# A change to a kernel

A Trainium2 kernel in Tile for eight cores. Each change is traced through the code before it is run; then its result is given, and at the end why.

## The inputs

From the reference program:

~~~python
kernel_name = 'mk_adj_ffn_d1_adj_r2_41131b'
~~~

The reference program's inputs, by name, type and shape, before any split over the cores:

~~~text
x: bfloat16 [1354, 256]
adj: bfloat16 [1354, 1354]
L0_gnn_W_sa: bfloat16 [256, 256]
L0_gnn_a_sa: bfloat16 [1, 512]
L0_gnn_W_gcnb: bfloat16 [256, 256]
L0_gnn_b_gcnb: bfloat16 [256]
L0_gnn_Wa: bfloat16 [1, 512]
L0_gnn_ba: bfloat16 [1]
L0_gnn_Wb: bfloat16 [1, 512]
L0_gnn_bb: bfloat16 [1]
L0_ffn_gate_w: bfloat16 [256, 16]
L0_ffn_routing_bias: bfloat16 [16]
L0_ffn_w1: bfloat16 [16, 256, 1365]
L0_ffn_w2: bfloat16 [16, 256, 1365]
L0_ffn_w3: bfloat16 [16, 1365, 256]
L0_ffn_sw1: bfloat16 [256, 1365]
L0_ffn_sw2: bfloat16 [256, 1365]
L0_ffn_sw3: bfloat16 [1365, 256]
~~~

## The kernel

This version passes the check below. Parts that the changes do not touch are left out, as marked.

~~~python
import concourse.bass as bass
from concourse import mybir
from concourse.masks import make_identity
BF = mybir.dt.bfloat16
F32 = mybir.dt.float32
ALU = mybir.AluOpType
ACT = mybir.ActivationFunctionType
AX = mybir.AxisListType
N, D, H, E = 1354, 256, 1365, 16
NT, LAST = 11, 74
OWN, HALF = 170, 85
HT = [128] * 10 + [85]
S, HS, NP, BIG, DUM = 256, 128, 5, 16384.0, 1360
TAB = DUM + S
FL = 340
PL = 256 + 16 + 4
U32, I32 = mybir.dt.uint32, mybir.dt.int32
ET = mybir.EngineType
def input_shard_spec():
    return {}
def kernel(tc, ins, outs):
    nc = tc.nc
    out = outs[0]
    x, adj = ins["x"], ins["adj"]
    with tc.sbuf_pool(name="const", bufs=1) as cp, \
# ... lines 26 to 33 stand in the diff
        xo = cp.tile([HALF, 2, D], BF, name="xo")
        nc.scalar.dma_start(out=xo[:], in_=x[bass.ds(start, OWN), :].rearrange("(h p) d -> p h d", p=HALF))
        ao = cp.tile([HALF, 2, N], BF, name="ao")
        nc.scalar.dma_start(out=ao[:], in_=adj[bass.ds(start, OWN), :].rearrange("(h p) d -> p h d", p=HALF))
        wsa = cp.tile([128, 2, D], BF, name="wsa")
        nc.scalar.dma_start(out=wsa[:], in_=ins["L0_gnn_W_sa"].rearrange("(k p) d -> p k d", p=128))
        prow = cp.tile([12, 128], BF, name="prow")
        for i, nm in enumerate(("L0_gnn_a_sa", "L0_gnn_Wa", "L0_gnn_Wb")):
            nc.sync.dma_start(out=prow[4 * i:4 * i + 4, :], in_=ins[nm].rearrange("o (k p) -> (o k) p", p=128))
        wgc = cp.tile([128, 2, D], BF, name="wgc")
        nc.sync.dma_start(out=wgc[:], in_=ins["L0_gnn_W_gcnb"].rearrange("(k p) d -> p k d", p=128))
        bgc = cp.tile([HALF, D], BF, name="bgc")
        nc.sync.dma_start(out=bgc[:], in_=ins["L0_gnn_b_gcnb"].rearrange("(o d) -> o d", o=1).to_broadcast([HALF, D]))
        bab = cp.tile([HALF, 2], BF, name="bab")
        nc.sync.dma_start(out=bab[:, 0:1], in_=ins["L0_gnn_ba"].rearrange("(o d) -> o d", o=1).to_broadcast([HALF, 1]))
        nc.sync.dma_start(out=bab[:, 1:2], in_=ins["L0_gnn_bb"].rearrange("(o d) -> o d", o=1).to_broadcast([HALF, 1]))
        gw = cp.tile([128, 2, E], BF, name="gw")
        nc.sync.dma_start(out=gw[:], in_=ins["L0_ffn_gate_w"].rearrange("(k p) e -> p k e", p=128))
        rb = cp.tile([HALF, E], BF, name="rb")
        nc.sync.dma_start(out=rb[:], in_=ins["L0_ffn_routing_bias"].rearrange("(o d) -> o d", o=1).to_broadcast([HALF, E]))
        ident = cp.tile([128, 128], BF, name="ident")
        make_identity(nc, ident[:])
        ident32 = cp.tile([128, 128], F32, name="ident32")
        mhalf = cp.tile([128, 13], F32, name="mhalf")
        nc.vector.memset(mhalf[:], -0.5)
        ones = cp.tile([128, 128], BF, name="ones")
        nc.vector.memset(ones[:], 1.0)
        wz = cp.tile([128, 512], BF, name="wz")
        nc.vector.memset(wz[:], 0.0)
        st = cp.tile([128, 13, 6], F32, name="st")
        nc.vector.memset(st[:], 1.0)
        W = []
        for j in range(4):
            W.append((wt.tile([128, 2, H], BF, name=f"w1_{j}"), wt.tile([128, 2, H], BF, name=f"w2_{j}"), wt.tile([128, 11, D], BF, name=f"w3_{j}")))
        W += W[0:2]
        def load_expert(j, e, behind=None):
# ... lines 70 to 78 left out
            if behind is not None:
                for d, b in zip(ds[:3], [behind] + ds):
                    tc.add_manual_dep(d.ins, b.ins.name, mybir.DependencyInfo(mybir.DependencyClass.Sync, mybir.DependencyReason.DATA), reason="rows first")
# ... lines 82 to 84 left out
        gp = tc.psum_pool(name="gp", bufs=1)
        man0 = tc.manual_schedule(engines={ET.PE, ET.DVE, ET.Activation, ET.Pool})
        with gp as gp, man0:
            rows = [128] * 10 + [LAST]
            idle = gp.tile([128, 512], F32, name="idle")
            def warm(n):
                for _ in range(n):
                    nc.tensor.matmul(idle[:], lhsT=ones[:], rhs=wz[:], start=True, stop=True)
            rr = cp.tile([128, 13], F32, name="rr")
            nbs = cp.tile([128, 13], F32, name="nbs")
            def norm_a(st, rr, lo, hi, p=128):
                n = hi - lo
                dd = wp.tile([128, 13], F32, tag="ln_d")
                vv = wp.tile([128, 13], F32, tag="ln_v")
                nc.vector.tensor_tensor(out=dd[:p, :n], in0=st[:p, lo:hi, 1], in1=st[:p, lo:hi, 4], op=ALU.subtract)
                nc.vector.tensor_tensor(out=vv[:p, :n], in0=st[:p, lo:hi, 2], in1=st[:p, lo:hi, 5], op=ALU.add)
                nc.vector.scalar_tensor_tensor(out=dd[:p, :n], in0=dd[:p, :n], scalar=64.0, in1=dd[:p, :n], op0=ALU.mult, op1=ALU.mult)
                nc.vector.tensor_tensor(out=vv[:p, :n], in0=vv[:p, :n], in1=dd[:p, :n], op=ALU.add)
                nc.vector.tensor_scalar(out=vv[:p, :n], in0=vv[:p, :n], scalar1=1.0 / D, scalar2=1e-5, op0=ALU.mult, op1=ALU.add)
                nc.gpsimd.tensor_tensor(out=rr[:p, lo:hi], in0=vv[:p, :n], in1=mhalf[:p, :n], op=ALU.pow)
            def norm_b(st, rr, nbs, lo, hi, p=128):
                n = hi - lo
                sm = wp.tile([128, 13], F32, tag="ln_s")
                nc.vector.tensor_tensor(out=sm[:p, :n], in0=st[:p, lo:hi, 1], in1=st[:p, lo:hi, 4], op=ALU.add)
                nc.vector.scalar_tensor_tensor(out=nbs[:p, lo:hi], in0=sm[:p, :n], scalar=-0.5, in1=rr[:p, lo:hi], op0=ALU.mult, op1=ALU.mult)
            def normalize(eng, out, src, k, r, rr=rr, nbs=nbs):
                if eng is nc.scalar:
                    nc.scalar.activation(out=out, in_=src, func=ACT.Identity, scale=rr[:r, k:k + 1], bias=nbs[:r, k:k + 1])
                else:
                    eng.tensor_scalar(out=out, in0=src, scalar1=rr[:r, k:k + 1], scalar2=nbs[:r, k:k + 1], op0=ALU.mult, op1=ALU.add)
            xn = cp.tile([128, NT, D], BF, name="xn")
            xno = cp.tile([HALF, 2, D], BF, name="xno")
            pv = gp.tile([128, 512], F32, name="pv")
            nc.vector.memset(pv[:, 0:32], 0.0)
            psr = pv[:, 16:32]
            pm = pv[:HALF, 64:128]
            xT0 = cp.tile([128, 2 * NT, 128], BF, name="xT0")
            def flip_x(g):
                pt = gp.tile([128, 8, 128], BF, tag="tr", bufs=3)
                n = 8 if g < 2 else 6
                for i in range(n):
                    k, q = divmod(8 * g + i, 2)
                    nc.tensor.transpose(pt[:, i, :rows[k]], xa[:rows[k], k, q * 128:(q + 1) * 128], ident[:rows[k], :rows[k]])
                nf = n if g < 2 else 4
                nc.scalar.copy(out=xT0[:, 8 * g:8 * g + nf, :], in_=pt[:, :nf, :])
                if g == 2:
                    nc.scalar.copy(out=xT0[:, 20:22, :LAST], in_=pt[:, 4:6, :LAST])
            aT = cp.tile([128, NT, OWN], BF, name="aT")
            def flip_a(ks, copy):
                pt = gp.tile([128, 5, 2, 86], BF, tag="tr", bufs=3)
                n, r = len(ks), rows[ks[0]]
                for k in ks:
                    for h in range(2):
# ... lines 138 to 150 stand in the diff
                        nc.tensor.matmul(psr[:rows[k], k:k + 1], lhsT=xT0[:, 2 * k + q, :rows[k]], rhs=vb[:, q, 1:2], start=(q == 0), stop=(q == 1))
# ... lines 152 to 249 stand in the diff
            nc.gpsimd.iota(gio[:], pattern=[[1, 8], [8, 3]], base=0, channel_multiplier=0, allow_small_or_imprecise_dtypes=True)
            g3 = cp.tile([128, 3], F32, name="g3")
            nc.vector.tensor_copy(out=g3[:], in_=gio[:, bass.ds(pid, 1), :].rearrange("p o j -> p (o j)"))
            eio = cp.tile([128, E], F32, name="eio")
            nc.gpsimd.iota(eio[:], pattern=[[1, E]], base=0, channel_multiplier=0, allow_small_or_imprecise_dtypes=True)
            eoh = cp.tile([128, 2, E], F32, name="eoh")
            nc.gpsimd.iota(eoh[:], pattern=[[-1, 2], [1, E]], base=0, channel_multiplier=0, allow_small_or_imprecise_dtypes=True)
            c2 = cp.tile([128, 1], F32, name="c2")
            nc.vector.tensor_scalar(out=c2[:], in0=g3[:, 0:1], scalar1=2.0, scalar2=None, op0=ALU.mult)
            nc.vector.tensor_scalar(out=ohs[:, 0:2, :], in0=eoh[:], scalar1=c2[:], scalar2=None, op0=ALU.is_equal)
            nc.vector.memset(offs[:, 0:2], BIG)
            iof = cp.tile([128, S], F32, name="iof")
            nc.gpsimd.iota(iof[:], pattern=[[1, S]], base=0, channel_multiplier=0, allow_small_or_imprecise_dtypes=True)
            iob = cp.tile([128, S], BF, name="iob")
            nc.vector.tensor_copy(out=iob[:], in_=iof[:])
            one16 = cp.tile([128, E], F32, name="one16")
            nc.vector.memset(one16[:], 1.0)
            ndum = cp.tile([HS, 2], F32, name="ndum")
            nc.gpsimd.iota(ndum[:], pattern=[[-HS, 2]], base=-DUM, channel_multiplier=-1, allow_small_or_imprecise_dtypes=True)
            onesm = cp.tile([HALF, 128], BF, name="onesm")
            nc.vector.memset(onesm[:], 1.0)
            um = cp.tile([HALF, 128], BF, name="um")
            nc.vector.memset(um[:], 1.0)
            nc.gpsimd.affine_select(out=um[:], in_=um[:], pattern=[[1, 128]], compare_op=ALU.is_gt, fill=0.0, base=0, channel_multiplier=-1)
            valid = cp.tile([HALF, 16], BF, name="valid")
# ... lines 275 to 280 stand in the diff
            nc.gpsimd.iota(auf[:, :, 1], pattern=[[0, 2]], base=0, channel_multiplier=1, allow_small_or_imprecise_dtypes=True)
            nc.vector.tensor_scalar(out=auf[:, :, 0], in0=auf[:, :, 0], scalar1=c2[:HALF], scalar2=None, op0=ALU.add)
            nc.vector.tensor_copy(out=mine[:, :, D + E:D + E + 2], in_=auf[:])
            nc.vector.memset(mine[:, :, D + E + 2:PL], 1.0)
            M = cp.tile([HALF, 17, E], BF, name="M")
            nc.vector.memset(M[:, 16, :], 0.0)
            tab = nc.dram_tensor("tab", [TAB, PL], BF)
# ... lines 288 to 303 stand in the diff
                    nc.tensor.matmul(pm[:, 2 * h:2 * h + 2], lhsT=(gT[:, k, hs] if k < 2 else xoT[:, k - 2, hs]), rhs=cols[:, 1:3].rearrange("p a b c -> p a (b c)")[:, :, k], start=(k == 0), stop=(k == 3))
# ... lines 305 to 324 stand in the diff
            pa = [gp.tile([HALF, D], F32, tag="tr", bufs=3, name="pa") for _ in range(2)]
            for h in range(2):
                for k in range(2):
                    nc.tensor.matmul(pa[h][:], lhsT=hT0[:, k, h * HALF:(h + 1) * HALF], rhs=wsa[:, k, :], start=(k == 0), stop=(k == 1))
            nc.vector.scalar_tensor_tensor(out=den[:], in0=eps[:], scalar=1e-5, in1=pm[:, 8:10], op0=ALU.mult, op1=ALU.add)
            nc.vector.reciprocal(out=den[:], in_=den[:])
            nc.vector.tensor_tensor(out=den[:], in0=den[:], in1=g[:, :, 0], op=ALU.mult)
# ... lines 332 to 350 stand in the diff
                nc.vector.bn_stats(out=st2[:, h, :], in_=y[:, h, :])
                pt = gp.tile([128, 2, HALF], F32, tag="tr", bufs=3)
# ... lines 353 to 389 stand in the diff
            every = cp.tile([HALF, 8, 2, PL], BF, name="every")
            with tc.collective(replica_groups=[list(range(8))], shared_outs=[every[:]], sems=1) as cc:
                (recv,) = cc.sems
                cc.remote_dma_broadcast_einops(every[:], mine[:], remote_sem=recv, repeat="R p h d -> S p R h d")
                cc.wait_inc(recv, 16, acquire=[every[:]])
            ev = every[:].rearrange("p r h d -> p (r h) d")
            nc.sync.dma_start(out=tab[0:DUM, :].rearrange("(s p) d -> p s d", p=HALF), in_=ev)
            def steps(gen, n=100):
                for _ in range(n):
                    if next(gen, True):
                        break
            def ffn_a(j, xt, n, fill=iter(()), per=0, hooks={}):
                w1, w2, w3 = W[j]
                hT = wp.tile([128, 11, S], BF, tag="hT")
                for t0 in range(0, 11, 2):
                    ts = list(range(t0, min(t0 + 2, 11)))
                    m, nt = HT[t0], len(ts)
                    pa = pp.tile([128, 2, S], F32, tag="a")
                    pb = pp.tile([128, 2, S], F32, tag="b")
                    for ps, wx in ((pa, w1), (pb, w2)):
                        for t in ts:
                            for k in range(2):
                                nc.tensor.matmul(ps[:m, t - t0, :n], lhsT=wx[:, k, t * 128:t * 128 + m], rhs=xt[:, k, :], start=(k == 0), stop=(k == 1))
                    sg = wp.tile([128, 2, S], F32, tag="sg", bufs=2)
                    nc.scalar.activation(out=sg[:m, :nt, :n], in_=pa[:m, :nt, :n], func=ACT.Silu)
                    nc.vector.tensor_tensor(out=hT[:m, t0:t0 + nt, :n], in0=sg[:m, :nt, :n], in1=pb[:m, :nt, :n], op=ALU.mult)
                    steps(fill, per)
                    hooks.get(t0 // 2, int)()
                return hT
            def ffn_b(j, hT, n, h):
                w3 = W[j][2]
                r = n // 2
                po = pp.tile([128, D], F32, tag="o")
                for t in range(11):
                    m = HT[t]
                    nc.tensor.matmul(po[:r], lhsT=hT[:m, t, h * r:(h + 1) * r], rhs=w3[:m, t, :], start=(t == 0), stop=(t == 10))
                return po
            yb = cp.tile([HALF, 2, D], BF, name="yb")
            hTs = ffn_a(0, xT, OWN)
            nc.vector.scalar_tensor_tensor(out=M[:, 0:16, :], in0=ev[:, :, D:D + E], scalar=0.0, in1=valid[:].unsqueeze(2).to_broadcast([HALF, 16, E]), op0=ALU.is_gt, op1=ALU.mult)
            prk = pp.tile([128, 17, E], F32, tag="tr")
            nc.tensor.matmul(prk[:].rearrange("p s e -> p (s e)"), lhsT=um[:], rhs=M[:].rearrange("p s e -> p (s e)"), start=True, stop=False)
            for s in range(16):
                nc.tensor.matmul(prk[:, s + 1:17, :], lhsT=onesm[:], rhs=M[:, s:s + 1, :].to_broadcast([HALF, 16 - s, E]), start=False, stop=(s == 15))
            Z = cp.tile([HALF, 16, E], F32, name="Z")
            nc.vector.scalar_tensor_tensor(out=Z[:], in0=prk[:HALF, 0:16, :], scalar=-BIG, in1=M[:, 0:16, :], op0=ALU.add, op1=ALU.mult)
            tot = cp.tile([128, E], F32, name="tot")
            nc.scalar.copy(out=tot[:], in_=prk[:, 16, :])
            eji = cp.tile([128, 4], I32, name="eji")
            def blocks():
                nb = cp.tile([128, E], F32, name="nb")
                nc.vector.tensor_scalar(out=nb[:], in0=tot[:], scalar1=1.0 / S, scalar2=0.5 - 0.5 / S, op0=ALU.mult, op1=ALU.add)
                yield
                nc.vector.tensor_scalar(out=nb[:], in0=nb[:], scalar1=8388608.0, scalar2=None, op0=ALU.add)
                yield
                nc.vector.tensor_scalar(out=nb[:], in0=nb[:], scalar1=-8388609.0, scalar2=0.0, op0=ALU.add, op1=ALU.max)
                yield
                incl = cp.tile([128, E], F32, name="incl")
                nc.vector.tensor_tensor_scan(out=incl[:], data0=one16[:], data1=nb[:], initial=0.0, op0=ALU.mult, op1=ALU.add)
# ... lines 449 to 453 left out
                lo = cp.tile([128, 3, E], F32, name="lo")
                g3b = g3[:].unsqueeze(2).to_broadcast([128, 3, E])
                nc.vector.tensor_tensor(out=lo[:], in0=incl[:].unsqueeze(1).to_broadcast([128, 3, E]), in1=g3b, op=ALU.is_gt)
                yield
                nc.vector.tensor_tensor(out=oh, in0=excl[:].unsqueeze(1).to_broadcast([128, 3, E]), in1=g3b, op=ALU.is_le)
                yield
                nc.vector.tensor_tensor(out=oh, in0=oh, in1=lo[:], op=ALU.mult)
                yield
                ej = cp.tile([128, 4], F32, name="ej")
                nc.vector.reduce_sum(out=ej[:, 3:4], in_=ohs[:, 4, :], axis=AX.X)
                yield
                nc.vector.tensor_tensor(out=lo[:], in0=oh, in1=eio[:].unsqueeze(1).to_broadcast([128, 3, E]), op=ALU.mult)
                yield
                nc.vector.reduce_sum(out=ej[:, 0:3], in_=lo[:], axis=AX.X)
# ... lines 468 to 471 left out
                nc.vector.tensor_tensor(out=lo[:], in0=oh, in1=excl[:].unsqueeze(1).to_broadcast([128, 3, E]), op=ALU.mult)
                yield
                nc.vector.reduce_sum(out=b0[:], in_=lo[:], axis=AX.X)
# ... lines 475 to 477 left out
                nc.vector.tensor_scalar(out=offs[:, 2:5], in0=b0[:], scalar1=float(S), scalar2=BIG - S, op0=ALU.mult, op1=ALU.add)
                yield
            pos = [dict() for _ in range(NP)]
            def pick(j, eng):
                zs = wp.tile([HALF, 16, E], F32, tag="zs")
                eng.tensor_tensor(out=zs[:], in0=Z[:], in1=ohs[:HALF, j:j + 1, :].to_broadcast([HALF, 16, E]), op=ALU.mult)
                return zs
            def act_onehot(out, nq):
                n = out.shape[-1]
                sq = wp.tile([HALF, S], F32, tag="sq")
                nc.scalar.activation(out=sq[:, :n], in_=iob[:HALF, 0:n], func=ACT.Square, bias=nq)
                nc.scalar.activation(out=out, in_=sq[:, :n], func=ACT.Relu, scale=-1.0, bias=one16[:HALF, 0:1])
            def rows(j, zs):
                q = wp.tile([HALF, 16], F32, tag="q")
                nc.vector.reduce_sum(out=q[:], in_=zs[:], axis=AX.X)
                yield
                nc.vector.tensor_scalar(out=q[:], in0=q[:], scalar1=offs[:HALF, j:j + 1], scalar2=None, op0=ALU.add)
                pos[j]["q"] = q
                yield
            def index(j, pr, c, fetch):
# ... lines 498 to 500 left out
                nc.vector.scalar_tensor_tensor(out=rid[:], in0=rs[:, :, c], scalar=float(HALF), in1=rs[:, :, c + 1], op0=ALU.mult, op1=ALU.add)
                dm = wp.tile([HS, 2], F32, tag="dm")
                nc.vector.scalar_tensor_tensor(out=dm[:], in0=rs[:, :, c + 2], scalar=-1.0, in1=ndum[:], op0=ALU.add, op1=ALU.mult)
                ri = wp.tile([HS, 2], I32, tag="ri", bufs=3)
                nc.vector.tensor_tensor(out=ri[:], in0=rid[:], in1=dm[:], op=ALU.add)
                pos[j].update(ri=ri, rs=rs)
                if fetch:
                    xg = wp.tile([HS, 2, PL], BF, tag="xg", bufs=3)
                    for h in range(2):
                        g = nc.gpsimd.indirect_dma_start(out=xg[:, h, :], out_offset=None, in_=tab[:, :], in_offset=bass.IndirectOffsetOnAxis(ap=ri[:, h:h + 1].bitcast(U32), axis=0))
                    pos[j].update(xg=xg, g=g)
            def onehot(j, zs, pool, act=0):
                if zs is None:
                    zs = pick(j, nc.vector)
                yield from rows(j, zs)
                q = pos[j]["q"]
                hh = wp.tile([HALF, 16, 2], F32, tag="hh")
                nc.vector.tensor_scalar(out=hh[:, :, 1], in0=q[:], scalar1=float(HS), scalar2=None, op0=ALU.is_ge)
                yield
                qi = wp.tile([HALF, 16], F32, tag="qi")
                nc.vector.scalar_tensor_tensor(out=qi[:], in0=hh[:, :, 1], scalar=-float(HS), in1=q[:], op0=ALU.mult, op1=ALU.add)
                A = wp.tile([HALF, 16, HS], BF, tag="A")
# ... lines 523 to 527 left out
                rb = wp.tile([HALF, 16, 2, 3], BF, tag="rb")
                nc.vector.tensor_tensor(out=rb[:], in0=ev[:, :, D + E:D + E + 3].unsqueeze(2).to_broadcast([HALF, 16, 2, 3]), in1=hh[:].unsqueeze(3).to_broadcast([HALF, 16, 2, 3]), op=ALU.mult)
                yield
                if act:
                    nq = wp.tile([HALF, 16], F32, tag="nq")
                    nc.vector.tensor_scalar(out=nq[:], in0=qi[:], scalar1=-1.0, scalar2=None, op0=ALU.mult)
# ... lines 534 to 538 left out
                pos[j].update(A=A, rb=rb, order=list(range(pool + act, 16)) + list(range(pool + act)))
            def locate(j):
                A, rb = pos[j]["A"], pos[j]["rb"]
                pr = pp.tile([HS, 2, 3], F32, tag="tr")
                for n, s in enumerate(pos[j]["order"]):
                    nc.tensor.matmul(pr[:].rearrange("p h c -> p (h c)"), lhsT=A[:, s, :], rhs=rb[:, s].rearrange("p h c -> p (h c)"), start=(n == 0), stop=(n == 15))
                index(j, pr, 0, True)
            def weights(j):
                w16 = pos[j]["xg"][:, :, D:D + E] if j else pos[j]["rs"][:, :, 0:E]
                wv = wp.tile([HS, 2, E], F32, tag="wv")
                nc.vector.tensor_tensor(out=wv[:], in0=w16, in1=ohs[:HS, j:j + 1, :].to_broadcast([HS, 2, E]), op=ALU.mult)
                ws = wp.tile([HS, 2], F32, tag="ws", bufs=3)
                nc.vector.reduce_sum(out=ws[:], in_=wv[:], axis=AX.X)
                pos[j].update(ws=ws, ys=wp.tile([HS, 2, D], BF, tag="ys", name="ys"))
            def flip(j):
                xg = pos[j]["xg"]
                xt = wp.tile([128, 2, S], BF, tag="xtg")
                for k, copy in enumerate((nc.vector.tensor_copy, nc.scalar.copy)):
                    pt = pp.tile([128, S], BF, tag="tr")
                    for h in range(2):
                        nc.tensor.transpose(pt[:, h * HS:(h + 1) * HS], xg[:, h, k * 128:(k + 1) * 128], ident[:HS, :HS])
                    copy(out=xt[:, k, :], in_=pt[:])
                return xt
            def put(j, h, po):
                ys, ri = pos[j]["ys"], pos[j]["ri"]
                nc.scalar.activation(out=ys[:, h, :], in_=po[:HS], func=ACT.Copy, scale=pos[j]["ws"][:, h:h + 1])
                d = nc.gpsimd.indirect_dma_start(out=acc[:, :], out_offset=bass.IndirectOffsetOnAxis(ap=ri[:, h:h + 1].bitcast(U32), axis=0), in_=ys[:, h, :], in_offset=None, compute_op=ALU.add)
                pos[j]["d%d" % h] = d
                if h:
                    tc.declare_no_dep(d.ins, pos[j]["d0"].ins, reason="disjoint rows")
            zs0 = pick(0, nc.vector)
            zs1 = pick(1, nc.gpsimd)
            steps(rows(0, zs0))
            pos_s = [ffn_b(0, hTs, OWN, 0)]
            q0 = pos[0]["q"]
            nq0 = cp.tile([HALF, 16], F32, name="nq0")
            nc.vector.tensor_scalar(out=nq0[:], in0=q0[:], scalar1=-1.0, scalar2=None, op0=ALU.mult)
            P = wp.tile([HALF, 16, S], BF, tag="P", bufs=1)
# ... lines 577 to 582 left out
            pos_s.append(ffn_b(0, hTs, OWN, 1))
            px = [pp.tile([128, S], F32, tag="tr", name="px") for _ in range(2)]
# ... lines 585 to 591 left out
            nc.scalar.copy(out=xt[:, 1, :], in_=px[1][:])
# ... lines 593 to 595 left out
            def own():
                for h in range(2):
                    nc.vector.tensor_tensor(out=yb[:, h, :], in0=pos_s[h][:HALF], in1=y[:, h, :], op=ALU.add)
                nc.sync.dma_start(out=acc[bass.ds(pid * OWN, OWN), :].rearrange("(h p) d -> p h d", p=HALF), in_=yb[:])
            pr = pp.tile([HS, 2, E + 3], F32, tag="tr")
            for h in range(2):
                for s in range(16):
                    nc.tensor.matmul(pr[:, h, :], lhsT=P[:, s, h * HS:(h + 1) * HS], rhs=ev[:, s, D:D + E + 3], start=(s == 0), stop=(s == 15))
# ... lines 604 to 640 left out
            with tc.collective(replica_groups=[list(range(8))], shared_outs=[parts[:], gat[:]], sems=2) as cc:
# ... lines 642 to 644 left out
                for n in (4, 2):
                    nc.vector.tensor_tensor(out=parts[:, 0:n, :], in0=parts[:, 0:n, :], in1=parts[:, n:2 * n, :], op=ALU.add)
                nc.vector.tensor_tensor(out=shard[:], in0=parts[:, 0, :], in1=parts[:, 1, :], op=ALU.add)
# ... lines 648 to 650 left out
            st = 169 * D
            nc.sync.dma_start(out=of[0:6 * st].rearrange("(r e) -> r e", r=6)[:, 0:127 * FL].rearrange("r (p f) -> p r f", f=FL), in_=gat[0:127, 0:6, :])
            nc.scalar.dma_start(out=of[6 * st:N * D].rearrange("(r p f) -> p r f", r=2, f=FL), in_=gat[:, 6:8, :])
            nc.sync.dma_start(out=of[0:6 * st].rearrange("(r e) -> r e", r=6)[:, 127 * FL:].unsqueeze(0), in_=gat[127:128, 0:6, 0:st - 127 * FL])
~~~

## The check

Each version is built for the chip and then run in the instruction-level simulator with its race detector on. The run must end, and the outputs must be finite and agree with the reference within bounds. A version can fail by a data race, a semaphore race, a deadlock, NaN or inf, wrong values, a read of memory that it has not written, or a refusal by the build. The simulator fills memory that was never written with NaN and refuses most reads of bytes that still belong to an earlier tile. Tile gives a tile its slot at its first write; tiles of one tag take their slots in the order in which the code first writes them, while other ready work may be reordered; a deadlock over slots is found when the kernel is built.

## Change 1, to the kernel above

~~~diff
--- before.py
+++ after.py
@@ -26,8 +26,8 @@
          tc.sbuf_pool(name="work", bufs=2) as wp, \
          tc.sbuf_pool(name="wts", bufs=1) as wt:
         xa = cp.tile([128, NT, D], BF, name="xa")
-        nc.sync.dma_start(out=xa[:, 0:6, :], in_=x[0:768, :].rearrange("(k p) d -> p k d", p=128))
-        nc.sync.dma_start(out=xa[:, 6:10, :], in_=x[768:1280, :].rearrange("(k p) d -> p k d", p=128))
+        nc.sync.dma_start(out=xa[:, 0:4, :], in_=x[0:512, :].rearrange("(k p) d -> p k d", p=128))
+        nc.sync.dma_start(out=xa[:, 4:10, :], in_=x[512:1280, :].rearrange("(k p) d -> p k d", p=128))
         nc.sync.dma_start(out=xa[:LAST, 10, :], in_=x[1280:N, :])
         pid = nc.partition_id()
         start = pid * 169 + pid // 7
@@ -138,13 +138,11 @@
                         nc.tensor.transpose(pt[:r, k - ks[0], h, :HALF], ao[:, h, k * 128:k * 128 + r], ident[:HALF, :HALF])
                 copy(out=aT[:r, ks[0]:ks[0] + n, :].rearrange("p k (h i) -> p k h i", h=2), in_=pt[:r, :n, :, :HALF])
             sr = cp.tile([128, NT], F32, name="sr")
-            s99 = cp.tile([128, NT], F32, name="s99")
             s01 = cp.tile([128, NT], F32, name="s01")
             def s_right(lo, hi):
                 nc.vector.tensor_tensor(out=sr[:, lo:hi], in0=psr[:, lo:hi], in1=rr[:, 2 + lo:2 + hi], op=ALU.mult)
                 nc.vector.scalar_tensor_tensor(out=sr[:, lo:hi], in0=nbs[:, 2 + lo:2 + hi], scalar=vs[:], in1=sr[:, lo:hi], op0=ALU.mult, op1=ALU.add)
-                nc.vector.tensor_scalar(out=s99[:, lo:hi], in0=sr[:, lo:hi], scalar1=0.99, scalar2=None, op0=ALU.mult)
-                nc.vector.tensor_scalar(out=s01[:, lo:hi], in0=sr[:, lo:hi], scalar1=-0.01, scalar2=None, op0=ALU.mult)
+                nc.vector.tensor_scalar(out=s01[:, lo:hi], in0=sr[:, lo:hi], scalar1=0.01, scalar2=None, op0=ALU.mult)
             def xv(lo, hi):
                 for k in range(lo, hi):
                     for q in range(2):
@@ -152,98 +150,21 @@
             un = cp.tile([128, NT, OWN], F32, name="un")
             ex = cp.tile([128, NT, OWN], BF, name="ex")
             eT = cp.tile([128, NT, OWN], BF, name="eT")
-            def relu_s(lo, hi):
+            def score(lo, hi):
                 for k in range(lo, hi):
                     r = rows[k]
-                    nc.vector.tensor_scalar(out=un[:r, k, :], in0=l99[:r], scalar1=s99[:r, k:k + 1], scalar2=0.0, op0=ALU.add, op1=ALU.max)
-                    nc.scalar.activation(out=ex[:r, k, :], in_=un[:r, k, :], func=ACT.Exp, scale=-1.0, bias=s01[:r, k:k + 1])
+                    nc.vector.tensor_scalar(out=un[:r, k, :], in0=l99[:r], scalar1=sr[:r, k:k + 1], scalar2=s01[:r, k:k + 1], op0=ALU.add, op1=ALU.max)
+            def expo(lo, hi):
+                r = rows[lo]
+                nc.scalar.activation(out=ex[:r, lo:hi, :], in_=un[:r, lo:hi, :], func=ACT.Exp, scale=-1.0)
             def mask(lo, hi):
                 r = rows[lo]
                 nc.vector.scalar_tensor_tensor(out=eT[:r, lo:hi, :], in0=aT[:r, lo:hi, :], scalar=0.0, in1=ex[:r, lo:hi, :], op0=ALU.not_equal, op1=ALU.mult)
             pag = gp.tile([128, 2, OWN], F32, name="pag")
             peg = gp.tile([128, 2, OWN], F32, name="peg")
-            def agg(dst, mat, q, lo, hi):
-                for k in range(lo, hi):
-                    nc.tensor.matmul(dst[:, q, :], lhsT=xn[:rows[k], k, q * 128:(q + 1) * 128], rhs=mat[:rows[k], k, :], start=(k == 0), stop=(k == NT - 1))
-            warm(8)
-            for k in range(3):
-                nc.vector.bn_stats(out=st[:, 2 + k, :], in_=xa[:, k, :])
-            flip_x(0)
-            for h in range(2):
-                nc.vector.bn_stats(out=st[:HALF, h, :], in_=xo[:, h, :])
-            for k in range(3, 6):
-                nc.vector.bn_stats(out=st[:, 2 + k, :], in_=xa[:, k, :])
-            flip_x(1)
-            norm_a(st, rr, 0, 8)
-            pvb = gp.tile([128, 12], BF, tag="tr", bufs=3)
-            nc.tensor.transpose(pvb[:], prow[:], ident[:12, :12])
-            cols = cp.tile([128, 3, 2, 2], BF, name="cols")
-            nc.scalar.copy(out=cols[:].rearrange("p a b c -> p (a b c)"), in_=pvb[:])
-            pw = gp.tile([128, 2, D], BF, tag="tr", bufs=3)
-            for k in range(2):
-                for q in range(2):
-                    nc.tensor.transpose(pw[:, q, k * 128:(k + 1) * 128], wsa[:, k, q * 128:(q + 1) * 128], ident[:])
-            wT = cp.tile([128, 2, D], BF, name="wT")
-            nc.scalar.copy(out=wT[:], in_=pw[:])
-            flip_x(2)
-            for k in range(2):
-                for q in range(2):
-                    nc.tensor.matmul(pv[:, 2 * k:2 * k + 2], lhsT=wT[:, q, k * 128:(k + 1) * 128], rhs=cols[:, 0, :, q], start=(q == 0), stop=(q == 1))
-            for k in range(6, 9):
-                nc.vector.bn_stats(out=st[:rows[k], 2 + k, :], in_=xa[:rows[k], k, :])
-            vb = cp.tile([128, 2, 2], BF, name="vb")
-            nc.vector.tensor_copy(out=vb[:].rearrange("p k s -> p (k s)"), in_=pv[:, 0:4])
-            vlb = cp.tile([128, 2, 128], BF, name="vlb")
-            nc.vector.tensor_copy(out=vlb[:], in_=vb[:, :, 0:1].to_broadcast([128, 2, 128]))
-            flip_a(range(0, 5), nc.scalar.copy)
-            for k in range(2):
-                nc.tensor.matmul(pv[:, 4:5], lhsT=ones[:], rhs=vb[:, k, 1:2], start=(k == 0), stop=(k == 1))
-            vs = cp.tile([128, 1], F32, name="vs")
-            xv(0, NT)
-            for k in range(9, NT):
-                nc.vector.bn_stats(out=st[:rows[k], 2 + k, :], in_=xa[:rows[k], k, :])
-            norm_a(st, rr, 8, 13)
-            nc.vector.tensor_copy(out=vs[:], in_=pv[:, 4:5])
-            norm_b(st, rr, nbs, 0, 8)
-            for h in range(2):
-                normalize(nc.vector, xno[:, h, :], xo[:, h, :], h, HALF)
-            flip_a(range(5, 10), nc.vector.tensor_copy)
-            xoT = cp.tile([128, 2, OWN], BF, name="xoT")
-            pt = gp.tile([128, 2, 2, 86], BF, tag="tr", bufs=3)
-            for k in range(2):
-                for h in range(2):
-                    nc.tensor.transpose(pt[:, k, h, :HALF], xno[:, h, k * 128:(k + 1) * 128], ident[:HALF, :HALF])
-            nc.scalar.copy(out=xoT[:].rearrange("p k (h i) -> p k h i", h=2), in_=pt[:, :, :, :HALF])
-            psl = gp.tile([128, OWN], F32, name="psl")
-            for k in range(2):
-                nc.tensor.matmul(psl[:], lhsT=vlb[:, k, :], rhs=xoT[:, k, :], start=(k == 0), stop=(k == 1))
-            l99 = cp.tile([128, OWN], F32, name="l99")
-            nc.scalar.activation(out=l99[:], in_=psl[:], func=ACT.Copy, scale=0.99)
-            s_right(0, 6)
-            flip_a(range(10, 11), nc.scalar.copy)
-            for h in range(2):
-                for k in range(2):
-                    nc.tensor.matmul(pm[:, 12 + h:13 + h], lhsT=xoT[:, k, h * HALF:(h + 1) * HALF], rhs=vb[:, k, 0:1], start=(k == 0), stop=(k == 1))
-            for k in range(0, 2):
-                normalize(nc.scalar, xn[:, k, :], xa[:, k, :], 2 + k, 128)
-            warm(2)
-            relu_s(0, 3)
-            relu_s(3, 6)
-            norm_b(st, rr, nbs, 8, 13)
-            for k in range(6, NT):
-                normalize(nc.gpsimd, xn[:rows[k], k, :], xa[:rows[k], k, :], 2 + k, rows[k])
-            for k in range(2, 4):
-                normalize(nc.scalar, xn[:, k, :], xa[:, k, :], 2 + k, 128)
-            s_right(6, NT)
-            mask(0, 3)
-            relu_s(6, NT)
-            for k in range(4, 6):
-                normalize(nc.vector, xn[:, k, :], xa[:, k, :], 2 + k, 128)
-            mask(3, 6)
-            agg(pag, aT, 0, 0, NT)
-            agg(pag, aT, 1, 0, NT)
-            mask(6, 10)
-            mask(10, 11)
+            def agg(dst, mat, q, order):
+                for n, k in enumerate(order):
+                    nc.tensor.matmul(dst[:, q, :], lhsT=xn[:rows[k], k, q * 128:(q + 1) * 128], rhs=mat[:rows[k], k, :], start=(n == 0), stop=(n == NT - 1))
             ohs = cp.tile([128, NP, E], F32, name="ohs")
             offs = cp.tile([128, NP], F32, name="offs")
             gio = cp.tile([128, 8, 3], F32, name="gio")
@@ -275,6 +196,7 @@
             nc.vector.memset(valid[:], 1.0)
             vv = valid[:, 0:12].rearrange("p (r t) -> p r t", t=2)[:, :, 1]
             nc.gpsimd.affine_select(out=vv, in_=vv, pattern=[[0, 6]], compare_op=ALU.is_gt, fill=0.0, base=HALF - 1, channel_multiplier=-1)
+            nc.vector.tensor_copy(out=ident32[:], in_=ident[:])
             mine = cp.tile([HALF, 2, PL], BF, name="mine")
             auf = cp.tile([HALF, 2, 2], F32, name="auf")
             nc.gpsimd.iota(auf[:, :, 0], pattern=[[1, 2]], base=0, channel_multiplier=0, allow_small_or_imprecise_dtypes=True)
@@ -288,16 +210,103 @@
             acc = nc.dram_tensor("acc", [TAB, D], BF)
             zero = cp.tile([HALF, 4, PL], BF, name="zero")
             nc.gpsimd.memset(zero[:], 0.0)
+            def stats(lo, hi):
+                for k in range(lo, hi):
+                    nc.vector.bn_stats(out=st[:rows[k], 2 + k, :], in_=xa[:rows[k], k, :])
+            warm(7)
+            for h in range(2):
+                nc.vector.bn_stats(out=st[:HALF, h, :], in_=xo[:, h, :])
+            stats(0, 1)
+            norm_a(st, rr, 0, 2, HALF)
+            flip_x(0)
+            stats(1, 4)
+            norm_b(st, rr, nbs, 0, 2, HALF)
+            for h in range(2):
+                normalize(nc.vector, xno[:, h, :], xo[:, h, :], h, HALF)
+            pvb = gp.tile([128, 12], BF, tag="tr", bufs=3)
+            nc.tensor.transpose(pvb[:], prow[:], ident[:12, :12])
+            cols = cp.tile([128, 3, 2, 2], BF, name="cols")
+            nc.scalar.copy(out=cols[:].rearrange("p a b c -> p (a b c)"), in_=pvb[:])
+            pw = gp.tile([128, 2, D], BF, tag="tr", bufs=3)
+            for k in range(2):
+                for q in range(2):
+                    nc.tensor.transpose(pw[:, q, k * 128:(k + 1) * 128], wsa[:, k, q * 128:(q + 1) * 128], ident[:])
+            wT = cp.tile([128, 2, D], BF, name="wT")
+            nc.scalar.copy(out=wT[:], in_=pw[:])
+            flip_x(1)
+            stats(4, 6)
+            norm_a(st, rr, 2, 8)
+            for k in range(2):
+                for q in range(2):
+                    nc.tensor.matmul(pv[:, 2 * k:2 * k + 2], lhsT=wT[:, q, k * 128:(k + 1) * 128], rhs=cols[:, 0, :, q], start=(q == 0), stop=(q == 1))
+            vb = cp.tile([128, 2, 2], BF, name="vb")
+            nc.vector.tensor_copy(out=vb[:].rearrange("p k s -> p (k s)"), in_=pv[:, 0:4])
+            vlb = cp.tile([128, 2, 128], BF, name="vlb")
+            nc.vector.tensor_copy(out=vlb[:], in_=vb[:, :, 0:1].to_broadcast([128, 2, 128]))
+            xoT = cp.tile([128, 2, OWN], BF, name="xoT")
+            pt = gp.tile([128, 2, 2, 86], BF, tag="tr", bufs=3)
+            for k in range(2):
+                for h in range(2):
+                    nc.tensor.transpose(pt[:, k, h, :HALF], xno[:, h, k * 128:(k + 1) * 128], ident[:HALF, :HALF])
+            nc.scalar.copy(out=xoT[:].rearrange("p k (h i) -> p k h i", h=2), in_=pt[:, :, :, :HALF])
+            flip_x(2)
+            stats(6, 8)
+            psl = gp.tile([128, OWN], F32, name="psl")
+            for k in range(2):
+                nc.tensor.matmul(psl[:], lhsT=vlb[:, k, :], rhs=xoT[:, k, :], start=(k == 0), stop=(k == 1))
+            l99 = cp.tile([128, OWN], F32, name="l99")
+            nc.scalar.activation(out=l99[:], in_=psl[:], func=ACT.Copy, scale=0.99)
+            for k in range(2):
+                nc.tensor.matmul(pv[:, 4:5], lhsT=ones[:], rhs=vb[:, k, 1:2], start=(k == 0), stop=(k == 1))
+            vs = cp.tile([128, 1], F32, name="vs")
+            nc.vector.tensor_copy(out=vs[:], in_=pv[:, 4:5])
+            xv(0, NT)
+            for k in range(2):
+                nc.tensor.matmul(pv[:, 32:48], lhsT=ones[:], rhs=gw[:, k, :], start=(k == 0), stop=(k == 1))
+            for h in range(2):
+                for k in range(2):
+                    nc.tensor.matmul(pm[:, 12 + h:13 + h], lhsT=xoT[:, k, h * HALF:(h + 1) * HALF], rhs=vb[:, k, 0:1], start=(k == 0), stop=(k == 1))
+            flip_a(range(0, 5), nc.scalar.copy)
+            flip_a(range(5, 10), nc.scalar.copy)
+            flip_a(range(10, 11), nc.scalar.copy)
+            stats(8, NT)
+            norm_a(st, rr, 8, 13)
+            norm_b(st, rr, nbs, 2, 8)
+            s_right(0, 6)
+            score(0, 4)
+            expo(0, 4)
+            score(4, 6)
+            warm(4)
+            norm_b(st, rr, nbs, 8, 13)
+            s_right(6, NT)
+            for k in (0, 1, 2, 6, 7, 8):
+                normalize(nc.gpsimd, xn[:, k, :], xa[:, k, :], 2 + k, 128)
+            mask(0, 4)
+            score(6, 8)
+            expo(4, 8)
+            score(8, NT)
+            expo(8, 10)
+            expo(10, NT)
+            for k in (3, 4):
+                normalize(nc.scalar, xn[:, k, :], xa[:, k, :], 2 + k, 128)
+            mask(4, 8)
+            for k in (5, 9, 10):
+                normalize(nc.vector, xn[:rows[k], k, :], xa[:rows[k], k, :], 2 + k, rows[k])
+            mask(8, 10)
+            mask(10, 11)
+            order = (0, 1, 2, 3, 4, 6, 7, 5, 9, 10, 8)
+            agg(pag, aT, 0, order)
+            agg(pag, aT, 1, order)
             for q in range(4):
                 nc.sync.dma_start(out=acc[q * 340:q * 340 + 340, :].rearrange("(s p) d -> p s d", p=HALF), in_=zero[:, :, 0:D])
             nc.sync.dma_start(out=acc[DUM:TAB, :].rearrange("(p k) d -> p k d", k=4), in_=zero[:64, 0:4, 0:D])
             nc.sync.dma_start(out=tab[DUM:TAB, :].rearrange("(p k) d -> p k d", k=4), in_=zero[:64, 0:4, :])
-            nc.vector.tensor_copy(out=ident32[:], in_=ident[:])
             gT = cp.tile([128, 2, OWN], BF, name="gT")
             nc.scalar.copy(out=gT[:], in_=pag[:])
-            agg(peg, eT, 0, 0, NT)
+            order = range(NT)
+            agg(peg, eT, 0, order)
             hT0 = cp.tile([128, 2, OWN], BF, name="hT0")
-            nc.scalar.copy(out=hT0[:, 0, :], in_=peg[:, 0, :])
+            nc.vector.tensor_copy(out=hT0[:, 0, :], in_=peg[:, 0, :])
             for h in range(2):
                 hs = slice(h * HALF, (h + 1) * HALF)
                 for k in range(4):
@@ -305,20 +314,20 @@
             pb = gp.tile([HALF, 2, D], F32, tag="tr", bufs=3)
             for h in range(2):
                 for k in range(2):
-                    nc.tensor.matmul(pb[:, h, :], lhsT=gT[:, k, h * HALF:(h + 1) * HALF], rhs=wgc[:, k, :], start=(k == 0), stop=(k == 1))
+                    nc.tensor.matmul(pb[:, h, :], lhsT=gT[:, k, h * HALF:(h + 1) * HALF], rhs=wgc[:, k, :], start=(k == 0), stop=False)
+                nc.tensor.matmul(pb[:, h, :], lhsT=ones[0:1, 0:HALF], rhs=bgc[0:1, :], start=False, stop=True)
             g = cp.tile([HALF, 2, 2], F32, name="g")
             den = cp.tile([HALF, 2], F32, name="den")
             eps = cp.tile([HALF, 2], F32, name="eps")
             nc.scalar.activation(out=eps[:], in_=pm[:, 12:14], func=ACT.Exp, scale=0.01)
             nc.vector.tensor_tensor(out=g[:], in0=pm[:, 0:4].rearrange("p (h c) -> p h c", c=2), in1=bab[:].unsqueeze(1).to_broadcast([HALF, 2, 2]), op=ALU.add)
             nc.scalar.activation(out=g[:], in_=g[:], func=ACT.Tanh, scale=0.5)
+            agg(peg, eT, 1, order)
+            nc.vector.tensor_scalar(out=g[:], in0=g[:], scalar1=0.5, scalar2=0.5, op0=ALU.mult, op1=ALU.add)
+            nc.vector.tensor_copy(out=hT0[:, 1, :], in_=peg[:, 1, :])
             zb = cp.tile([HALF, 2, D], F32, name="zb")
-            nc.vector.tensor_tensor(out=zb[:], in0=pb[:], in1=bgc[:].unsqueeze(1).to_broadcast([HALF, 2, D]), op=ALU.add)
-            agg(peg, eT, 1, 0, NT)
-            nc.vector.tensor_copy(out=hT0[:, 1, :], in_=peg[:, 1, :])
-            nc.vector.tensor_scalar(out=g[:], in0=g[:], scalar1=0.5, scalar2=0.5, op0=ALU.mult, op1=ALU.add)
-            for h in range(2):
-                nc.scalar.activation(out=zb[:, h, :], in_=zb[:, h, :], func=ACT.Copy, scale=g[:, h, 1:2])
+            for h in range(2):
+                nc.scalar.activation(out=zb[:, h, :], in_=pb[:, h, :], func=ACT.Copy, scale=g[:, h, 1:2])
             for h in range(2):
                 for k in range(NT):
                     nc.tensor.matmul(pm[:, 8 + h:9 + h], lhsT=eT[:rows[k], k, h * HALF:(h + 1) * HALF], rhs=ones[:rows[k], 0:1], start=(k == 0), stop=(k == NT - 1))
@@ -332,19 +341,17 @@
             x5 = cp.tile([HALF, 2, D], F32, name="x5")
             y = cp.tile([HALF, 2, D], F32, name="y")
             st2 = cp.tile([HALF, 2, 6], F32, name="st2")
+            mv = cp.tile([HALF, 2, 2], F32, name="mv")
             rr2 = cp.tile([HALF, 2], F32, name="rr2")
             nbs2 = cp.tile([HALF, 2], F32, name="nbs2")
             yT = cp.tile([128, 2, OWN], F32, name="yT")
             gw32 = cp.tile([128, 2, E], F32, name="gw32")
-            nc.gpsimd.tensor_copy(out=gw32[:], in_=gw[:])
+            nc.gpsimd.tensor_scalar(out=x5[:], in0=xo[:], scalar1=0.5, scalar2=None, op0=ALU.add)
             for h in range(2):
                 nc.vector.scalar_tensor_tensor(out=zb[:, h, :], in0=pa[h][:], scalar=den[:, h:h + 1], in1=zb[:, h, :], op0=ALU.mult, op1=ALU.add)
                 nc.scalar.activation(out=zb[:, h, :], in_=zb[:, h, :], func=ACT.Tanh, scale=0.5)
-                nc.vector.tensor_scalar(out=x5[:, h, :], in0=xo[:, h, :], scalar1=0.5, scalar2=None, op0=ALU.add)
-            for k in range(2):
-                nc.tensor.matmul(pm[:, 48:64], lhsT=ones[:, 0:HALF], rhs=gw[:, k, :], start=(k == 0), stop=(k == 1))
-            csb = cp.tile([HALF, E], F32, name="csb")
-            warm(4)
+            nc.vector.scalar_tensor_tensor(out=gw32[:], in0=pv[:, 32:48].unsqueeze(1).to_broadcast([128, 2, E]), scalar=-1.0 / D, in1=gw[:], op0=ALU.mult, op1=ALU.add)
+            warm(2)
             for h in range(2):
                 hs = slice(h * HALF, (h + 1) * HALF)
                 nc.vector.scalar_tensor_tensor(out=y[:, h, :], in0=zb[:, h, :], scalar=0.5, in1=x5[:, h, :], op0=ALU.mult, op1=ALU.add)
@@ -353,37 +360,37 @@
                 for k in range(2):
                     nc.tensor.transpose(pt[:, k, :], y[:, h, k * 128:(k + 1) * 128], ident32[:HALF, :HALF])
                 nc.scalar.copy(out=yT[:, :, hs], in_=pt[:])
+            for h in range(2):
+                nc.vector.bn_aggr(out=mv[:, h, :], in_=st2[:, h, :])
+            nc.gpsimd.tensor_scalar(out=rr2[:], in0=mv[:, :, 1], scalar1=1e-5, scalar2=-0.5, op0=ALU.add, op1=ALU.pow)
+            for h in range(2):
+                hs = slice(h * HALF, (h + 1) * HALF)
                 for k in range(2):
                     nc.tensor.matmul(pm[:, 16 + E * h:16 + E * (h + 1)], lhsT=yT[:, k, hs], rhs=gw32[:, k, :], start=(k == 0), stop=(k == 1))
-                warm(2)
-            norm_a(st2, rr2, 0, 2, HALF)
-            nc.vector.tensor_copy(out=csb[:], in_=pm[:, 48:64])
-            norm_b(st2, rr2, nbs2, 0, 2, HALF)
+            warm(4)
             lg = cp.tile([HALF, 2, E], F32, name="lg")
             exg = cp.tile([HALF, 2, E], F32, name="exg")
             m8 = cp.tile([HALF, 2, 8], F32, name="m8")
-            for h in range(2):
-                nc.vector.scalar_tensor_tensor(out=lg[:, h, :], in0=csb[:], scalar=nbs2[:, h:h + 1], in1=rb[:], op0=ALU.mult, op1=ALU.add)
+            nc.vector.scalar_tensor_tensor(out=nbs2[:], in0=mv[:, :, 0], scalar=-1.0, in1=rr2[:], op0=ALU.mult, op1=ALU.mult)
+            for h in range(2):
+                nc.vector.scalar_tensor_tensor(out=lg[:, h, :], in0=pm[:, 16 + E * h:16 + E * (h + 1)], scalar=rr2[:, h:h + 1], in1=rb[:], op0=ALU.mult, op1=ALU.add)
             normalize(nc.scalar, mine[:, 0, 0:D], y[:, 0, :], 0, HALF, rr2, nbs2)
-            for h in range(2):
-                nc.vector.scalar_tensor_tensor(out=lg[:, h, :], in0=pm[:, 16 + E * h:16 + E * (h + 1)], scalar=rr2[:, h:h + 1], in1=lg[:, h, :], op0=ALU.mult, op1=ALU.add)
             for h in range(2):
                 nc.vector.max(out=m8[:, h, :], in_=lg[:, h, :])
             nc.vector.tensor_tensor(out=exg[:], in0=lg[:], in1=m8[:, :, 0:1].to_broadcast([HALF, 2, E]), op=ALU.subtract)
             last_exp = nc.scalar.activation(out=exg[:], in_=exg[:], func=ACT.Exp)
-            nc.vector.tensor_tensor(out=lg[:], in0=lg[:], in1=m8[:, :, 3:4].to_broadcast([HALF, 2, E]), op=ALU.is_ge)
             normalize(nc.vector, mine[:, 1, 0:D], y[:, 1, :], 1, HALF, rr2, nbs2)
-            nc.vector.tensor_tensor(out=exg[:], in0=exg[:], in1=lg[:], op=ALU.mult)
             sm = cp.tile([HALF, 2], F32, name="sm")
-            nc.vector.reduce_sum(out=sm[:], in_=exg[:], axis=AX.X)
+            for h in range(2):
+                nc.vector.scalar_tensor_tensor(out=exg[:, h, :], in0=lg[:, h, :], scalar=m8[:, h, 3:4], in1=exg[:, h, :], op0=ALU.is_ge, op1=ALU.mult, accum_out=sm[:, h:h + 1])
             nc.vector.reciprocal(out=sm[:], in_=sm[:])
             nc.vector.tensor_tensor(out=mine[:, :, D:D + E], in0=exg[:], in1=sm[:].unsqueeze(2).to_broadcast([HALF, 2, E]), op=ALU.mult)
             xT = cp.tile([128, 2, OWN], BF, name="xT")
-            pt = gp.tile([128, 2, 2, 86], BF, tag="tr", bufs=3)
-            for h in range(2):
+            for h in range(2):
+                pt = gp.tile([128, 2, 86], BF, tag="tr", bufs=3)
                 for k in range(2):
-                    nc.tensor.transpose(pt[:, k, h, :HALF], mine[:, h, k * 128:(k + 1) * 128], ident[:HALF, :HALF])
-            nc.vector.tensor_copy(out=xT[:].rearrange("p k (h i) -> p k h i", h=2), in_=pt[:, :, :, :HALF])
+                    nc.tensor.transpose(pt[:, k, :HALF], mine[:, h, k * 128:(k + 1) * 128], ident[:HALF, :HALF])
+                nc.vector.tensor_copy(out=xT[:, :, h * HALF:(h + 1) * HALF], in_=pt[:, :, :HALF])
         pp = tc.psum_pool(name="ps", bufs=2)
         man = tc.manual_schedule(engines={ET.PE, ET.DVE, ET.Activation, ET.Pool})
         with pp as pp, man:
~~~

### Trace

1. Hunks in order.
 - xa load split at tile 4 instead of 6.
 - `s99` dropped; `s01` now 0.01·sr.
 - `relu_s` becomes `score` (DVE) and `expo` (ACT); `agg` takes an order; the old statistics block is removed.
 - `ident32` copy moved up into the constants.
 - New statistics block after the constants: PSUM pv, psl, tag "tr"; new columns pv[:, 32:48].
 - bgc enters pb by a matmul; `hT0[:, 0]` is copied on DVE; zb reads pb directly.
 - `mv`, `gw32`, x5 on Pool, `bn_aggr`, rr2 by Pool pow, csb removed.
 - Gating with `accum_out`; xT in two transposed halves.

2. xa. The loads cover 0:4, 4:10 and row tile 10 up to 74. 512/128 = 4 and 768/128 = 6, so shapes fit. `stats` reads `xa[:rows[k], k, :]`, only 74 rows for k=10, and those are loaded.

3. Names. `score` reads l99 and `s_right` reads vs; both are closures called after `l99 = cp.tile` and `vs = cp.tile`. `rows` is later rebound by `def rows(j, zs)`, but every use as a list runs before that. `st = 169 * D` also comes last. cols, vb, vlb, xoT and wT are all still made, each before its first reader.

4. Statistics columns. `st` is memset to 1.0. xo fills columns 0,1 on 85 partitions; stats(0,1), (1,4), (4,6) fill 2..7; (6,8), (8,11) fill 8..12. norm_a runs 0:2 (85 rows), 2:8, 8:13, each after its columns; norm_b runs the same ranges after it. Are rr/nbs rows 85..127 of columns 0,1 read? `normalize(..., h, HALF)` uses them with r=85, and norm_b(0,2) reads rr there on the same 85 rows. `s_right(0, 6)` reads columns 2..7 on 128 rows, `s_right(6, NT)` 8..12, after norm_b(8,13). Rows 74..127 of column 12 come from the memset: v = 2/256+1e-5, finite. The psr rows there are 0 from `memset(pv[:, 0:32], 0.0)`.

5. Score algebra. Old exponent: −max(0.99l+0.99s, 0) − 0.01s. New: −max(0.99l+s, 0.01s), and pulling 0.01s out of the max gives the same value. Both pointer scalars are F32, as the shared dtype register requires. expo(0,4) follows score(0,4); expo(4,8) follows score(4,6) and (6,8); expo(8,10) and (10,11) follow score(8,11). The last has r=74, matching un's written rows. Masks cover 0:4, 4:8, 8:10 and 10:11, so eT is complete.

6. xn. Pool does 0,1,2,6,7,8; ACT 3,4; DVE 5,9,10 with rows[k]. All eleven are present. Column 2+8=10 is ready for Pool because norm_b(8,13) precedes it. The order tuple (0,1,2,3,4,6,7,5,9,10,8) holds eleven distinct indices; start falls at n=0, stop at n=10.

7. PSUM budget: idle 1, tr 3, pv 1, pag 1, peg 1, psl 1 = 8 banks. pb is 2·256·4 = 2048 B, one bank exactly. flip_x's tile is 8·128·2 = 2048 B.

8. Does a new start in pv's bank break an open group? The Trainium skill's PSUM page says a first matmul clears written bits over the bank, not data. Each group there (pv 0:2, 2:4, 4:5, psr columns, 32:48, pm 0:4, 8:10, 12:14, 16:48) is issued start-to-stop before the next, and MATMULs complete in order. So data survive. Columns 32:48 are touched by nothing else: psr is 16:32, and pm starts at 64 and uses up to 64+48. gw32 finds the sums intact.

9. pb: per h, k=0 starts, k=1 continues, and `lhsT=ones[0:1, 0:HALF], rhs=bgc[0:1, :]` adds the bias with K=1 and stops; h=1 begins afterwards. The contraction shapes are 1×85 and 1×256, both BF and starting at partition 0. Then `activation(in_=pb[:, h, :], scale=g[:, h, 1:2])` gives (pb+b)·g as before, with the g scaling on DVE ahead of it.

10. Slots of "tr", three: flip_x0 (1), pvb (2), pw (3), flip_x1 (4), xoT's pt (5), flip_x2 (6), flip_a (7,8,9), pb (10), pa (11,12), y's pt (13,14), xT's pt (15,16). Slot 4 needs copy 1 on ACT; 5 needs cols; 6 needs wT; all earlier on ACT. Slot 13 needs zb's ACT reads of pb; 14 and 15 need DVE's reads of pa; 16 needs yT's first copy. Each release comes before the claim, so no slot wait points forward.

11. Cross-engine order under the manual schedule. PE's pv matmul waits for wT (ACT); psl waits for vlb (DVE) and xoT (ACT); xoT waits for xno (DVE), which waits for the first Pool pow. Pool reaches that pow after iotas, selects and the zero memset, none of which waits for later work. DVE's vs copy waits for PE's 4:5 group, and PE's xv then waits for that read. DVE's mask(0,4) waits for expo(0,4) and the aT copies, which ACT places earlier. agg(peg, 1) waits for DVE's copy of peg[:, 0], which precedes the g operations. All edges run forward in code order; the cycle question closes there.

12. Gate. ones.T @ gw puts the column sum on all 128 partitions; `scalar=-1.0 / D` makes gw minus its mean. y@gw32 equals (y−mean)@gw, so lg = pm·rr2 + rb is the old expression without csb. The instruction has one PSUM tensor input, pv, and gw from SBUF, so it stays within the single-PSUM-input limit.

13. mv: bn_aggr of six statistics gives mean and variance. norm_a's own arithmetic, (M2a+M2b+64d²)/256, is that population variance. rr2 = (var+1e-5)^−0.5 on Pool, SBUF only. Is pow legal there? norm_a already issues pow on Pool by `tensor_tensor`; for the immediate form the Trainium skill does not say. nbs2 = −mean·rr2, written before both mine normalisations.

14. x5 on Pool reads xo and writes all [85,2,256] before y; SBUF only. GpSimd touches no PSUM anywhere in the change.

15. Gating sum: `(lg >= m8[3]) * exg`, in place, with accum_out into sm[:, h:h+1]. The elementwise output matches the old pair; both sm columns are written before the reciprocal. The accumulator's operator is not printed; a sum is what the old `reduce_sum` gave. All tiles are F32, so no low-precision accumulation. lg is no longer overwritten, and `is_ge` reads the logits.

16. xT: pt[:, k, :85] starts at byte 0 or 172, both multiples of 4; the odd last element zeroes only pad column 85. The copy has shape [128,2,85] on both sides, and halves 0:85 and 85:170 fill xT.

17. Weighing. Data, slots and order all close. The riskiest new access is pv[:, 32:48], held long in a shared bank; it is closed by disjoint columns and closed groups (step 8). The remaining doubt is a build rule or meaning for Pool's immediate pow and for accum_out. The forecast is that the version passes.

Verdict before the run: it passes the check (chance of passing: 82 in 100).

### Result

The version was refused by the build.

~~~text
AssertionError: tensor_scalar on nc.gpsimd: op0=add and op1=pow must each be one of bypass, add, subtract, mult, max, min, is_equal, is_gt, is_ge, is_le, is_lt, the Pool engine's TENSOR_SCALAR op set (neuron-cc: NCC_IXCG966 "Instruction engine check failed (Pool)"; a bit-vector op pair is a Vector-engine-only form there, NCC_IBIR766). not_equal and the bit-vector ops run on nc.vector.tensor_scalar; divide, pow, mod and abs_max on neither engine's tensor_scalar
~~~

## Trying a fix

The message refuses a `tensor_scalar` on `nc.gpsimd` with op0=add and op1=pow: pow is outside Pool's set for that instruction, and it adds that neither engine's `tensor_scalar` takes pow, so moving the line to DVE would not help. Among the printed lines only the change's `rr2` line has this pair. Step 13 raised the immediate form as a doubt and let it stand. The old code reached `rr2` through `norm_a`, whose pow is a Pool `tensor_tensor` against `mhalf`, a form the first kernel builds. A repair that keeps the pow must supply var + 1e-5 by a permitted op and the pow by `tensor_tensor`. Pool's add alone is the form of the `x5` line, and `mhalf[:HALF, 0:2]` holds -0.5 in F32. Both stay on Pool, so `bn_aggr` and the `mv` scheme remain. The other printed Pool `tensor_scalar` lines, `x5` and `normalize`, use only add and mult.

~~~diff
--- before.py
+++ after.py
@@ -363,5 +363,6 @@
             for h in range(2):
                 nc.vector.bn_aggr(out=mv[:, h, :], in_=st2[:, h, :])
-            nc.gpsimd.tensor_scalar(out=rr2[:], in0=mv[:, :, 1], scalar1=1e-5, scalar2=-0.5, op0=ALU.add, op1=ALU.pow)
+            nc.gpsimd.tensor_scalar(out=rr2[:], in0=mv[:, :, 1], scalar1=1e-5, scalar2=None, op0=ALU.add)
+            nc.gpsimd.tensor_tensor(out=rr2[:], in0=rr2[:], in1=mhalf[:HALF, 0:2], op=ALU.pow)
             for h in range(2):
                 hs = slice(h * HALF, (h + 1) * HALF)
~~~

Both instructions use forms that the build met before the refused line. Shapes are [85, 2] throughout, and the in-place pow reads and writes the same elements on the same partitions. No tile, slot or PSUM access is added, and no Pool wait points forward. The remaining risk is a fault that the refusal hid, chiefly `accum_out` on `scalar_tensor_tensor`: a build rule there, or an operator other than a sum. A pass is likelier than not. Chance of passing: 82 in 100.

The patched version passed the check.

The run confirms that the split `rr2` lines build and that the version, which was not run on a chip, agrees with the reference, `accum_out` included. The patch cures the fault for the check. It gives up only the fusion of add and power into one instruction. The add could as well stand on `nc.vector`, where `norm_a` has it.

## Why change 1 failed

The deciding rule comes from the message: both ops of a Pool `tensor_scalar` must belong to that instruction's own set, whatever another Pool instruction accepts.

Before the change, `norm_a(st2, rr2, 0, 2, HALF)` kept to it. Its last two instructions are a `tensor_scalar` on `nc.vector` with mult and add, then a power by `tensor_tensor` on Pool. The change fused the add and the power into a form that has no power.

On a chip. The build refuses this version, so no program exists and nothing reaches a chip.

The trace in hindsight. Step 13 reached the line and asked "Is pow legal there?", then moved on. Its only support was that "norm_a already issues pow on Pool by `tensor_tensor`", which is a different instruction; legality there says nothing of `tensor_scalar`. Step 17 kept the doubt but still forecast a pass.

A printed hint was available. `norm_a` applies `scalar2=1e-5` with add on `nc.vector`, yet spends a separate Pool instruction and a whole constant tile, `mhalf`, on the exponent. An immediate -0.5 would make that tile needless if the form were allowed. This suggests the limit; the op set itself appears only in the message.

Step 17's other doubt, `accum_out`, and its riskiest access, `pv[:, 32:48]`, both remain in the patched version, which passed the check, so neither was a fault there.

To carry over. When a change writes or alters an `nc.gpsimd.tensor_scalar`, check each of op0 and op1 against that instruction's own op set; `ALU.pow` is accepted by Pool's `tensor_tensor`, but by the message `tensor_scalar` takes it on neither Pool nor the Vector engine.
